# A change to a kernel

A Trainium2 kernel in raw Bass. Each change is traced through the code before it is run; then its result is given, and at the end why.

## The inputs

From the reference program:

~~~python
kernel_name = 'mk_seq_postln_d1_jaxref_r8_995574'
_drawn_inputs = setup_inputs
def setup_inputs(seed: int=0):
    np.random.seed(seed)
    _w = jnp.asarray
    def _L0_attn_setup():
        import jax, jax.numpy as jnp
        import numpy as np
        B, S, DM = (2, 256, 256)
        H, KVH, HD = (16, 4, 128)
        REP = H // KVH
        ROPE_BASE = 10000.0
        EPS = 1e-06
        def _rope_tables(seq_len, dim):
            inv_freq = 1.0 / ROPE_BASE ** (jnp.arange(0, dim, 2, dtype=jnp.float32) / dim)
            t = jnp.arange(seq_len, dtype=jnp.float32)
            freqs = jnp.outer(t, inv_freq)
            emb = jnp.concatenate([freqs, freqs], -1)
            return (jnp.cos(emb), jnp.sin(emb))
        def _rotate_half(x):
            d = x.shape[-1] // 2
            return jnp.concatenate([-x[..., d:], x[..., :d]], axis=-1)
        key = jax.random.key(seed)
        k0, k1, k2, k3, k4 = jax.random.split(key, 5)
        w = lambda k, o, i: jax.random.normal(k, (o, i), jnp.float32) * (1.0 / np.sqrt(i))
        return {'x': jax.random.normal(k0, (B, S, DM), jnp.float32), 'Wq': w(k1, H * HD, DM), 'Wk': w(k2, KVH * HD, DM), 'Wv': w(k3, KVH * HD, DM), 'Wo': w(k4, DM, H * HD)}
    _L0_attn_in = _L0_attn_setup()
    def _L0_ffn_setup():
        import jax, jax.numpy as jnp
        import numpy as np
        D_MODEL = 256
        HIDDEN = int(2 * D_MODEL * 4 / 3)
        def ternary_quant(w):
            s = jnp.mean(jnp.abs(w))
            q = jnp.clip(jnp.round(w / s), -1.0, 1.0) * s
            return w + jax.lax.stop_gradient(q - w)
        key = jax.random.key(seed)
        k0, k1, k2, k3 = jax.random.split(key, 4)
        x = jax.random.normal(k0, (4, 512, D_MODEL), dtype=jnp.float32)
        std_in = 1.0 / np.sqrt(D_MODEL)
        std_h = 1.0 / np.sqrt(HIDDEN)
        w1 = jax.random.uniform(k1, (HIDDEN, D_MODEL), jnp.float32, -std_in, std_in)
        w3 = jax.random.uniform(k2, (HIDDEN, D_MODEL), jnp.float32, -std_in, std_in)
        w2 = jax.random.uniform(k3, (D_MODEL, HIDDEN), jnp.float32, -std_h, std_h)
        return {'x': x, 'w1': w1, 'w3': w3, 'w2': w2}
    _L0_ffn_in = _L0_ffn_setup()
    _d = {'L0_attn_x': _L0_attn_in['x'], 'L0_attn_Wq': _L0_attn_in['Wq'], 'L0_attn_Wk': _L0_attn_in['Wk'], 'L0_attn_Wv': _L0_attn_in['Wv'], 'L0_attn_Wo': _L0_attn_in['Wo'], 'L0_ffn_w1': _L0_ffn_in['w1'], 'L0_ffn_w3': _L0_ffn_in['w3'], 'L0_ffn_w2': _L0_ffn_in['w2']}
    _x0 = _d['L0_attn_x']
    _d['L0_attn_x'] = jax.random.normal(jax.random.fold_in(jax.random.key(seed), 1), (1, 1024, 256), dtype=_x0.dtype)
    del _x0
    return _d
def setup_inputs(seed=0):
    import zlib
    import numpy as np
    out = dict(_drawn_inputs(seed))
    spreads = {}
    factors = {}
    for name, (base, spread) in spreads.items():
        noise = np.random.default_rng([zlib.crc32(name.encode()), seed]).standard_normal(out[name].shape)
        drawn = base * np.exp(spread * noise) if base else spread * noise
        out[name] = jnp.asarray(drawn.astype(out[name].dtype))
    for name, factor in factors.items():
        out[name] = (out[name] * factor).astype(out[name].dtype)
    return out
~~~

## The kernel

This version passes the check below. Parts that the changes do not touch are left out, as marked.

~~~python
from contextlib import ExitStack
import numpy as np
import concourse.bass as bass
from concourse import mybir
P = 128
F32 = mybir.dt.float32
F32R = mybir.dt.float32r
ALU = mybir.AluOpType
ACT = mybir.ActivationFunctionType
S, DM = 1024, 256
HEADS, KV_HEADS, HD = 16, 4, 128
REP = HEADS // KV_HEADS
HIDDEN = int(2 * DM * 4 / 3)
ROPE_BASE = 10000.0
DEN_EPS = 1e-6
LN_EPS = 1e-5
CHUNKS = S // P
KT = DM // P
GROUPS = KV_HEADS
GW = REP * HD
VW = HD + 1
VS = HD + 2
HALF = HD // 2
HALVES = 2
HALF_S = S // HALVES
TILES = HALF_S // P
HC = -(-HIDDEN // P)
HW = HIDDEN // HC + 1
HID = [min(HW, HIDDEN - j * HW) for j in range(HC)]
ROPE_W = HALF + HD
PIECE = KT * GW
LOOP = 4
FFN_LOOP = 12
class Stage:
    def __init__(self, sem, per, whole):
# ... lines 36 to 41 stand in the diff
            return ctx.enter_context(nc.sbuf_tensor(name, shape, dt))
        def sem(name):
            return ctx.enter_context(nc.semaphore(name))
        def stage(name, per=1, whole=LOOP):
            return Stage(sem(name), per, whole)
# ... lines 47 to 50 left out
        x_all = sb("x_all", [P, CHUNKS, DM])
        xt_all = sb("xt_all", [P, KT, S])
        raw = sb("raw", [P, 3 * PIECE])
        w_hi = sb("w_hi", [P, KT * 6 * GW], F32R)
# ... lines 55 to 57 left out
        N1, N2 = KT * HIDDEN, HC * DM
        raw_ffn = sb("raw_ffn", [P, 2 * N1 + N2])
        raw1 = raw_ffn[:, 0:N1]
        raw3 = raw_ffn[:, N1:2 * N1]
        raw2 = raw_ffn[:, 2 * N1:]
        waste = raw[:, 0:N2]
# ... lines 64 to 94 left out
        neg_half = sb("neg_half", [P, TILES])
        x1t_hi = sb("x1t_hi", [P, KT, S], F32R)
        x1t_lo = sb("x1t_lo", [P, KT, S], F32R)
        mv2 = sb("mv2", [P, TILES, 2])
        stats2 = sb("stats2", [P, TILES, 6])
        veps2 = sb("veps2", [P, TILES])
        rstd2 = sb("rstd2", [P, TILES])
        shift2 = sb("shift2", [P, TILES])
        ones = sb("ones", [P, P])
        wsum = sb("wsum", [P, 4])
        scale = sb("scale", [P, 12])
# ... lines 106 to 111 stand in the diff
        w_lo_u = w_lo[:, :].rearrange("p (u k n) -> p u k n", u=6, k=KT)
        tanh_h = [rc[0], rc[1]]
        gate_a = rs[0]
        gate = [rs[1], k_rot]
        ps = ctx.enter_context(nc.psum_tensor("ps", [P, 8, 512], F32))
        proj_ps = [ps[:, 0, :], ps[:, 1, :]]
        turn_ps = ps[:, 2, :]
        score_ps = ps[:, 3, :]
        o_ps = ps[:, 4:6, 0:2 * VS].rearrange("p b (h w) -> p b h w", w=VS)
# ... lines 121 to 128 stand in the diff
        s_xt = sem("other_xt_loaded")
        s_x = sem("x_loaded")
        s_w = [sem(f"weight_slot_loaded{i}") for i in range(len(slots))]
# ... lines 132 to 140 left out
        p_q = stage("q_projected", GROUPS)
# ... lines 142 to 150 left out
        a_q = stage("q_exp_relu", GROUPS)
# ... lines 152 to 156 left out
        a_x1 = stage("x1_high_split")
        a_abs = sem("w1_w2_summed")
        v_x = stage("x_low_split")
        v_kr = stage("k_multiplied")
        v_qr = stage("q_multiplied", GROUPS)
# ... lines 162 to 164 left out
        v_pr = stage("probs_ready", GROUPS)
# ... lines 166 to 169 left out
        v_al = stage("attn_low_split", GROUPS)
        v_y = stage("residual_added")
        v_bs = stage("stats_ready")
        v_mv = stage("mean_ready")
        v_ve = stage("variance_ready")
        v_x1 = stage("x1_ready")
# ... lines 176 to 182 stand in the diff
        g_ql = stage("q_low_split", GROUPS)
        g_rs = stage("rstd_ready")
        g_x1 = stage("x1_kept")
        f_h = stage("h1_h3_ready", HC, FFN_LOOP)
        f_y = stage("y2_added", HC, FFN_LOOP)
        f_th = stage("tanh_ready", HC, FFN_LOOP)
        f_gh = stage("gate_high_split", HC, FFN_LOOP)
        f_a = stage("gate_silu_ready", HC, FFN_LOOP)
        f_g = stage("gate_ready", HC, FFN_LOOP)
        f_gl = stage("gate_low_split", HC, FFN_LOOP)
# ... lines 193 to 201 stand in the diff
        H0, H1 = 0, FFN_LOOP
        def start_at_one_round(eng, *stages):
            for st in stages:
# ... lines 205 to 212 stand in the diff
        IN_SLOT = [["k", 0], ["v", 1], [2], [3]]
        ROTATED_IN_SLOT = [["k", 0], [1], [2], [3]]
# ... lines 215 to 217 left out
        for u in UNITS:
            src = wd[u] if u in wd else wq_t[:, u * GW:(u + 1) * GW]
# ... lines 220 to 236 left out
                eng.wait_ge(v_wlo, BY_DVE.index(i) + 1)
        def bank(u):
# ... lines 239 to 244 stand in the diff
        block = ctx.enter_context(nc.Block())
        @block.sync
        def _(sp):
            xt_src = x_t.rearrange("(k p) s -> p k s", p=P)
            early = 2 * P + ROPE_W
            def wait_used(i):
                wait_low_split(sp, i)
                if i < NU:
                    st = {"k": p_k, "v": p_v}.get(UNITS[i], p_q)
                    sp.wait_ge(st.sem, st.done(0, 0 if st is not p_q else UNITS[i]))
# ... lines 255 to 267 left out
            sp.dma_start(x_all[:, :, :], x_seq.rearrange("(c p) d -> p c d", p=P)).then_inc(s_x, 16)
# ... lines 269 to 271 left out
            sp.dma_start(raw1.rearrange(kn, k=KT), w1_t.rearrange("(k p) n -> p k n", p=P)).then_inc(s_w1, 16)
            sp.dma_start(raw3.rearrange(kn, k=KT), w3_t.rearrange("(k p) n -> p k n", p=P)).then_inc(s_w3, 16)
            full = (HC - 1) * HW
            sp.dma_start(raw2[0:HW, 0:(HC - 1) * DM].rearrange("p (j n) -> p j n", n=DM),
                         w2_t[0:full, :].rearrange("(j p) n -> p j n", p=HW)).then_inc(s_w2, 16)
            sp.dma_start(raw2[0:HID[-1], (HC - 1) * DM:], w2_t[full:HIDDEN, :]).then_inc(s_w2, 16)
            for half in (H0, H1):
                for s in range(TILES):
                    sp.wait_ge(f_o.sem, f_o.done(half, s))
                    row = half // FFN_LOOP * TILES + s
                    sp.dma_start(out[row * P:(row + 1) * P, :], x_all[:, row, :]).then_inc(s_out, 16)
            sp.wait_ge(s_out, 16 * CHUNKS)
        @block.tensor
        def _(pe):
            start_at_one_round(pe, p_k, p_v, p_q, p_qt, p_kt, p_sc, p_o, p_at, p_y, p_x1t, f_h, f_y)
            def project(c, u):
                if u == "k":
                    pe.wait_ge(a_x.sem, a_x.done(c))
                    pe.wait_ge(v_x.sem, v_x.done(c))
                    pe.wait_ge(v_qr.sem, v_qr.done(c - LOOP, 2))
                elif u == 0:
                    pe.wait_ge(v_qr.sem, v_qr.done(c, -1))
                elif u == "v":
                    pe.wait_ge(v_kr.sem, v_kr.done(c))
                elif u == 1:
                    pe.wait_ge(v_qr.sem, v_qr.done(c, 0))
                elif u == 2:
                    pe.wait_ge(a_v.sem, a_v.done(c))
                else:
                    pe.wait_ge(v_qr.sem, v_qr.done(c, 1))
# ... lines 302 to 308 left out
            def project_first(i):
# ... lines 310 to 313 left out
                elif u == 1:
                    pe.wait_ge(v_qr.sem, v_qr.done(0, 0))
                elif u == 2:
                    pe.wait_ge(a_v.sem, a_v.done(0))
                elif u == 3:
                    pe.wait_ge(v_qr.sem, v_qr.done(0, 1))
# ... lines 320 to 323 left out
            def turn_q(c, g, first=False):
# ... lines 325 to 329 left out
                else:
                    pe.wait_ge(a_q.sem, a_q.done(c, g - 1))
# ... lines 332 to 335 left out
            def turn_k(c, par, first=False):
                pe.wait_ge(v_kf.sem, v_kf.done(c))
                pe.wait_ge(a_q.sem, a_q.done(c, 0 if first else -1))
                for g in range(GROUPS):
                    last = nc.tensor.transpose(turn_ps[:, g * P:(g + 1) * P],
                                               kf[par][:, g * HD:(g + 1) * HD], ident)
                ends(last, p_kt)
            def scores(c, g, par):
# ... lines 344 to 347 left out
                pe.wait_ge(v_pr.sem, v_pr.done(c, g - 1))
                parts = [(kt_lo, q_hi), (kt_hi, q_hi), (kt_hi, q_lo)]
                for n, (kp, qp) in enumerate(parts):
                    last = nc.tensor.matmul(score_ps, kp[par][:, g * P:(g + 1) * P], qp[:, :],
                                            start=(n == 0), stop=(n == 2))
                ends(last, p_sc)
            def attend(c, g, par, no_state=False, last_chunk=False):
                pe.wait_ge(v_pr.sem, v_pr.done(c, g))
# ... lines 356 to 359 left out
                for h in range(REP):
                    o = o_ps[:, h // 2, h % 2, 0:VW]
                    last = nc.tensor.matmul(o, probs[:, h * P:(h + 1) * P], v1[par][:, g, 0:VW],
                                            start=True, stop=no_state)
                    if not no_state:
                        last = nc.tensor.matmul(o, qf[g % 2][:, h * P:(h + 1) * P], state[:, g, 0:VW],
                                                start=False, stop=True)
                if not last_chunk:
                    last = nc.tensor.matmul(upd_ps, kf[par][:, g * HD:(g + 1) * HD],
                                            v1[par][:, g, 0:VW], start=True, stop=True)
                ends(last, p_o)
# ... lines 371 to 377 stand in the diff
                                               attn[:, h * HD:(h + 1) * HD], ident)
                ends(last, p_at)
            def out_project(c, g):
                pe.wait_ge(v_al.sem, v_al.done(c, g))
                if g == 0:
                    pe.wait_ge(v_y.sem, v_y.done(c, -1))
                for h in range(REP):
                    hh = g * REP + h
                    parts = [(at_lo, wo_hi), (at_hi, wo_hi), (at_hi, wo_lo)]
                    for n, (ap, wp) in enumerate(parts):
                        last = nc.tensor.matmul(y_ps, ap[:, h * P:(h + 1) * P], wp[:, hh, :],
                                                start=(hh == 0 and n == 0),
                                                stop=(hh == HEADS - 1 and n == 2))
                if g == GROUPS - 1:
                    ends(last, p_y)
# ... lines 393 to 403 stand in the diff
                at = half // FFN_LOOP * HALF_S
                n = HID[j]
                for T, dst in zip((T1, T3), h_ps[pair]):
                    for k in range(KT):
                        for m, xp in enumerate([x1t_lo, x1t_hi]):
                            last = nc.tensor.matmul(dst[0:n, :], T[:, k, j * HW:j * HW + n],
                                                    xp[:, k, at:at + HALF_S],
# ... lines 411 to 423 stand in the diff
                if not first:
                    turn_attn(*before(c, g))
# ... lines 426 to 453 left out
            pe.wait_ge(a_abs, 3)
            pe.wait_ge(v_abs, 1)
            pe.wait_ge(v_pr.sem, v_pr.done(0, 3))
            nc.tensor.matmul(score_ps[:, 0:4], ones[:, :], wsum[:, :], start=True, stop=True).then_inc(p_sum, 1)
            pe.wait_ge(v_scale, 2)
# ... lines 459 to 463 left out
            for g in range(GROUPS):
                if g < GROUPS - 1:
# ... lines 466 to 492 stand in the diff
            turn_x1(C7)
            down(H0, HC - 2)
            down(H0, HC - 1)
# ... lines 496 to 506 stand in the diff
                    pe.wait_ge(f_r.sem, f_r.done(H0, TILES - 1))
                if j >= 2:
                    down(H1, j - 2)
            down(H1, HC - 2)
            down(H1, HC - 1)
        @block.scalar
        def _(act):
            start_at_one_round(act, a_x, a_q, a_qh, a_k, a_kt, a_v, a_at, a_x1, f_th, f_gh, f_o)
            def copy(out_ap, in_ap):
                return nc.scalar.activation(out_ap, in_ap, ACT.Copy)
            def split_x(c):
                if c is not LOOP:
                    act.wait_ge(p_q.sem, p_q.done(c, -1))
                ends(copy(xc_hi[:, :, :], xt_all[:, :, rows_of(c)]), a_x)
            def split_weight(i):
                act.wait_ge(s_w[i % len(slots)], 16 * (i // len(slots) + 1))
                copy(split_piece(i)[0], raw_piece(i)).then_inc(s_whi, 1)
# ... lines 524 to 540 left out
            def copy_v(c, par):
                act.wait_ge(p_v.sem, p_v.done(c))
                act.wait_ge(p_o.sem, p_o.done(c - 2 * LOOP, GROUPS - 1))
                ends(copy(v1[par][:, :, 0:HD], bank("v").rearrange("p (g d) -> p g d", g=GROUPS)), a_v)
            def split_kt(c, par):
                act.wait_ge(p_kt.sem, p_kt.done(c))
                ends(copy(kt_hi[par][:, :], turn_ps), a_kt)
            def split_attn(c, g):
                act.wait_ge(p_at.sem, p_at.done(c, g))
# ... lines 550 to 557 stand in the diff
                    split_x(c + LOOP)
                q_parts(*nxt)
# ... lines 560 to 571 left out
            def sum_w1():
# ... lines 573 to 576 left out
                nc.scalar.activation(waste[:, 0:N1], raw1, ACT.Abs, accum_out=wsum[:, 0:1]).then_inc(a_abs, 1)
            def sum_w2():
                full, p, q = (HC - 1) * DM, HID[0], HID[-1]
                act.wait_ge(s_w2, 32)
                act.wait_ge(a_abs, 1)
                nc.scalar.activation(waste[0:p, 0:full], raw2[0:p, 0:full], ACT.Abs,
                                     accum_out=wsum[0:p, 2:3]).then_inc(a_abs, 1)
                act.wait_ge(a_abs, 2)
                nc.scalar.activation(waste[0:q, full:N2], raw2[0:q, full:N2], ACT.Abs,
                                     accum_out=wsum[0:q, 3:4]).then_inc(a_abs, 1)
            def tanh(half, j, pair):
                n = HID[j]
                act.wait_ge(f_h.sem, f_h.done(half, j))
                if j >= 2:
                    act.wait_ge(f_a.sem, f_a.done(half, j - 2))
                ends(nc.scalar.activation(tanh_h[j % 2][0:n, :], h_ps[pair][0][0:n, :], ACT.Tanh,
                                          scale=scale[0:n, 6:7]), f_th)
            def split_gate(half, j):
                n = HID[j]
                act.wait_ge(f_g.sem, f_g.done(half, j))
# ... lines 597 to 608 stand in the diff
            k_parts(0)
            copy_v(0, 0)
# ... lines 611 to 632 left out
            for g in range(GROUPS):
# ... lines 634 to 638 left out
                if g == 1:
                    act.wait_ge(g_q.sem, g_q.done(C7, 3))
# ... lines 641 to 668 stand in the diff
                               v_al, v_y, v_bs, v_mv, v_ve, v_x1, v_xl, f_a, f_g, f_gl, f_r, f_bs,
                               f_mv, f_ve, f_nb)
            def split_x(c):
                dve.wait_ge(a_x.sem, a_x.done(c))
                ends(nc.vector.tensor_tensor(xc_lo[:, :, :], xt_all[:, :, rows_of(c)],
                                             xc_hi[:, :, :].bitcast(F32), ALU.subtract), v_x)
            def split_weight(i):
                hi, lo = split_piece(i)
                dve.wait_ge(s_whi, i + 1)
                nc.vector.tensor_tensor(lo, raw_piece(i), hi.bitcast(F32), ALU.subtract).then_inc(v_wlo, 1)
            def rotate(c, u):
# ... lines 680 to 683 left out
                else:
                    dve.wait_ge(p_q.sem, p_q.done(c, u))
# ... lines 686 to 691 left out
                src = bank(u).rearrange("p (a e) -> p a e", e=HALF)
# ... lines 693 to 696 left out
                last = nc.vector.tensor_tensor(rs[b][:, :].rearrange(halves, t=2, e=HALF),
# ... lines 698 to 709 left out
            def make_qf(c, g):
                dve.wait_ge(a_q.sem, a_q.done(c, g))
# ... lines 712 to 722 left out
            def normalise(c, g, last_chunk=False):
                dve.wait_ge(p_o.sem, p_o.done(c, g))
                ends(nc.vector.tensor_scalar(den[:, :].rearrange("p (b h) -> p b h", b=2),
                                             o_ps[:, :, :, HD], DEN_EPS, None, ALU.add), v_de)
                if not last_chunk:
                    ends(nc.vector.tensor_tensor(state[:, g, 0:VW], upd_ps, state[:, g, 0:VW],
                                                 ALU.add), v_st)
                dve.wait_ge(v_de.sem, v_de.done(c, g))
                ends(nc.vector.reciprocal(rden[:, :], den[:, :]), v_rden)
                dve.wait_ge(v_rden.sem, v_rden.done(c, g))
                dve.wait_ge(p_at.sem, p_at.done(c, g - 1))
                rb = rden[:, :].rearrange("p (b h) -> p b h", b=2).unsqueeze(3).to_broadcast([P, 2, 2, HD])
                ends(nc.vector.tensor_tensor(attn[:, :].rearrange("p (b h d) -> p b h d", b=2, h=2),
                                             o_ps[:, :, :, 0:HD], rb, ALU.mult), v_at)
            def split_attn(c, g):
# ... lines 738 to 748 stand in the diff
                ends(nc.vector.bn_aggr(mv[:, :], stats[:, :]), v_mv)
                dve.wait_ge(v_mv.sem, v_mv.done(c))
                ends(nc.vector.tensor_scalar(veps[:, :], mv[:, 1:2], LN_EPS, None, ALU.add), v_ve)
            def make_x1(c):
                dve.wait_ge(g_rs.sem, g_rs.done(c))
                dve.wait_ge(p_x1t.sem, p_x1t.done(c, -1))
                dve.wait_ge(g_x1.sem, g_x1.done(c, -1))
                ends(nc.vector.tensor_scalar(x1c[:, :], res[:, :], mv[:, 0:1], rstd[:, :],
# ... lines 757 to 764 stand in the diff
                dve.wait_ge(s_set, 2)
                nc.vector.tensor_reduce(wsum[:, 1:2], raw3, mybir.AxisListType.X, ALU.add,
                                        apply_absolute_value=True).then_inc(v_abs, 1)
            def slot(c, g, par, first=False, x1=True, weights=(), sum_weights=False):
# ... lines 769 to 783 left out
                    rotate(c + LOOP, u)
                if g == 2:
# ... lines 786 to 808 stand in the diff
                if j:
                    dve.wait_ge(f_g.sem, f_g.done(half, j - 1))
                ends(nc.vector.scalar_tensor_tensor(gate_a[0:n, :], tanh_h[j % 2][0:n, :], 1.0,
                                                    h_ps[pair][0][0:n, :], ALU.add, ALU.mult), f_a)
# ... lines 813 to 839 stand in the diff
            nc.vector.memset(ones[:, :], 1.0)
            nc.vector.memset(neg_half[:, :], -0.5).then_inc(s_set, 1)
# ... lines 842 to 868 left out
            nc.vector.tensor_scalar(scale[:, 0:3], score_ps[:, 0:3], inv, None, ALU.mult).then_inc(v_scale, 1)
            dve.wait_ge(v_scale, 1)
            nc.vector.scalar_tensor_tensor(scale[:, 2:3], score_ps[:, 3:4], inv, scale[:, 2:3],
                                           ALU.mult, ALU.add).then_inc(v_scale, 1)
            dve.wait_ge(v_scale, 2)
            nc.vector.tensor_scalar(scale[:, 3:6], scale[:, 0:3], 0.5, None, ALU.mult)
            nc.vector.tensor_scalar(scale[:, 8:11], scale[:, 0:3], -0.5, None, ALU.mult)
            nc.vector.tensor_scalar(scale[:, 6:7], scale[:, 0:1], 0.5, None, ALU.mult)
            nc.vector.tensor_scalar(scale[:, 7:8], scale[:, 0:1], scale[:, 1:2], 0.5, ALU.mult,
                                    ALU.mult).then_inc(v_scale, 1)
            with dve.Fori(LOOP, C7 - 2 * LOOP + 1, 2 * LOOP) as c:
                for g in range(GROUPS):
# ... lines 881 to 944 stand in the diff
            def split_weight(i):
                hi, lo = split_piece(i)
                pool.wait_ge(s_whi, i + 1)
                nc.gpsimd.tensor_tensor(lo, raw_piece(i), hi.bitcast(F32), ALU.subtract).then_inc(g_wlo, 1)
            def add_rotation(c, u):
                b = PRODUCTS[u]
                if u == "k":
                    pool.wait_ge(v_kr.sem, v_kr.done(c))
                    pool.wait_ge(a_k.sem, a_k.done(c, -1))
                    dst, st = k_rot, g_k
                else:
                    pool.wait_ge(v_qr.sem, v_qr.done(c, u))
                    pool.wait_ge(p_qt.sem, p_qt.done(c - LOOP, u))
                    dst, st = q_rot[u], g_q
                ends(nc.gpsimd.tensor_tensor(dst[:, :], rc[b][:, :], rs[b][:, :], ALU.add), st)
            def q_low(c, g):
                pool.wait_ge(a_qh.sem, a_qh.done(c, g))
                ends(nc.gpsimd.tensor_tensor(q_lo[:, :], qf[g % 2][:, :], q_hi[:, :].bitcast(F32),
                                             ALU.subtract), g_ql)
            def power(c):
                pool.wait_ge(v_ve.sem, v_ve.done(c))
                ends(nc.gpsimd.tensor_tensor(rstd[:, :], veps[:, :], neg_half[:, 0:1], ALU.pow), g_rs)
            def keep_x1(c):
# ... lines 968 to 973 stand in the diff
                    add_rotation(c + LOOP, u)
                if g == 0 and not first:
# ... lines 976 to 987 left out
            slot(0, 1, x1=False)
            split_weight(8)
# ... lines 990 to 1012 stand in the diff
    angle = np.outer(np.arange(S, dtype=np.float32), inv_freq).astype(np.float32)
    cos, sin = np.cos(angle), np.sin(angle)
# ... lines 1015 to 1037 left out
~~~

## The check

Each version is built for the chip and then run in the instruction-level simulator with its race detector on. The run must end, and the outputs must be finite and agree with the reference within bounds. A version can fail by a data race, a semaphore race, a deadlock, NaN or inf, wrong values, a read of memory that it has not written, or a refusal by the build. The simulator fills memory that was never written with NaN and refuses most reads of bytes that still belong to an earlier tile.

## Change 1, to the kernel above

~~~diff
--- before.py
+++ after.py
@@ -36,6 +36,8 @@
         self.sem, self.step, self.whole = sem, whole // per, whole
     def done(self, base, k=0):
         return base + self.whole + (k + 1) * self.step
+    def part_done(self, base, k, part):
+        return base + self.whole + k * self.step + (part + 1) * (self.step // 2)
 def build(nc, x_seq, x_t, wq_t, wk_t, wv_t, wo_t, w1_t, w3_t, w2_t, tables, out):
     with ExitStack() as ctx:
         def sb(name, shape, dt=F32):
@@ -106,6 +108,8 @@
         T1 = w_hi[:, 0:N1].rearrange("p (k n) -> p k n", k=KT)
         T3 = w_hi[:, N1:2 * N1].rearrange("p (k n) -> p k n", k=KT)
         T2 = w_hi[:, 2 * N1:2 * N1 + N2].rearrange("p (j n) -> p j n", j=HC)
+        below1, below2 = waste[:, 0:N1], waste[:, 0:N2]
+        below3 = w_hi[:, 2 * N1 + N2:3 * N1 + N2]
         g_hi = w_lo[:, 0:HC * HALF_S].rearrange("p (j n) -> p j n", j=HC)
         g_lo = w_lo[:, HC * HALF_S:2 * HC * HALF_S].rearrange("p (j n) -> p j n", j=HC)
         w_hi_u = w_hi[:, :].rearrange("p (u k n) -> p u k n", u=6, k=KT)
@@ -121,8 +125,9 @@
         upd_ps = ps[:, 4, 2 * VS:2 * VS + VW]
         at_ps = ps[:, 6, :]
         y_ps = ps[:, 7, 0:DM]
-        h_ps = [(ps[:, 0, :], ps[:, 1, :]), (ps[:, 6, :], ps[:, 7, :])]
-        y2_ps = [ps[:, b, 0:DM] for b in (4, 5, 2, 3)]
+        h_ps = [(ps[:, 0, :], ps[:, 1, :]), (ps[:, 2, :], ps[:, 3, :])]
+        y2_ps = [ps[:, b, 0:DM] for b in (4, 5, 6, 7)]
+        last_x1t_ps = ps[:, 0, 0:DM]
         s_const = sem("first_tables_loaded")
         s_rope = sem("other_tables_loaded")
         s_xt0 = sem("first_xt_loaded")
@@ -176,7 +181,7 @@
         v_xl = stage("x1_low_split")
         v_abs = sem("w3_summed")
         v_scale = sem("weight_scales_ready")
-        v_neg = sem("below_ready")
+        g_neg = sem("below_ready")
         v_t = sem("ternary_ready")
         g_k = stage("k_rotated")
         g_q = stage("q_rotated", GROUPS)
@@ -193,9 +198,9 @@
         f_r = stage("y2_residual_added", TILES, FFN_LOOP)
         f_bs = stage("y2_stats_ready", TILES, FFN_LOOP)
         f_mv = stage("y2_mean_ready", TILES, FFN_LOOP)
-        f_ve = stage("y2_variance_ready", 1, FFN_LOOP)
-        f_rs = stage("y2_rstd_ready", 1, FFN_LOOP)
-        f_nb = stage("y2_shift_ready", 1, FFN_LOOP)
+        f_ve = stage("y2_variance_ready", 2, FFN_LOOP)
+        f_rs = stage("y2_rstd_ready", 2, FFN_LOOP)
+        f_nb = stage("y2_shift_ready", 2, FFN_LOOP)
         f_o = stage("out_ready", TILES, FFN_LOOP)
         s_out = sem("out_stored")
         C6, C7 = (CHUNKS - 2) * LOOP, (CHUNKS - 1) * LOOP
@@ -205,8 +210,8 @@
                 eng.sem_inc(st.sem, st.whole)
         def skip_first_chunk(eng, *stages):
             start_at_one_round(eng, *stages)
-        def ends(inst, st):
-            inst.then_inc(st.sem, st.step)
+        def ends(inst, st, parts=1):
+            inst.then_inc(st.sem, st.step // parts)
         def before(c, g):
             return (c, g - 1) if g else (c - LOOP, GROUPS - 1)
         UNITS = ["k", 0, "v", 1, 2, 3]
@@ -239,6 +244,7 @@
             return proj_ps[UNITS.index(u) % 2]
         def rows_of(c):
             return bass.ds(c * (P // LOOP), P)
+        PARTS = [slice(0, HALF_S // 2), slice(HALF_S // 2, HALF_S)]
         def r2(half, s):
             b = [kf[0], kf[1], probs, attn][half // FFN_LOOP * 2 + s // 2]
             return b[:, (s % 2) * DM:(s % 2 + 1) * DM]
@@ -371,7 +377,7 @@
             def turn_attn(c, g):
                 pe.wait_ge(v_at.sem, v_at.done(c, g))
                 pe.wait_ge(v_al.sem, v_al.done(c, g - 1))
-                if g == 1:
+                if g == (2 if c is C7 else 1):
                     pe.wait_ge(v_xl.sem, v_xl.done(c - LOOP))
                 for h in range(REP):
                     last = nc.tensor.transpose(at_ps[:, h * P:(h + 1) * P],
@@ -393,11 +399,12 @@
             def turn_x1(c):
                 pe.wait_ge(v_x1.sem, v_x1.done(c))
                 if c is C7:
-                    pe.wait_ge(v_al.sem, v_al.done(c, GROUPS - 1))
+                    pe.wait_ge(f_g.sem, f_g.done(H0, HC - 2))
                 else:
-                    pe.wait_ge(v_al.sem, v_al.done(c + LOOP, 0))
+                    pe.wait_ge(v_al.sem, v_al.done(c + LOOP, 1 if c is C6 else 0))
+                dst = last_x1t_ps if c is C7 else at_ps
                 for k in range(KT):
-                    last = nc.tensor.transpose(at_ps[:, k * P:(k + 1) * P],
+                    last = nc.tensor.transpose(dst[:, k * P:(k + 1) * P],
                                                x1c[:, k * P:(k + 1) * P], ident)
                 ends(last, p_x1t)
             def hidden(half, j, pair):
@@ -411,13 +418,20 @@
                                                     start=(k == 0 and m == 0), stop=(k == KT - 1 and m == 1))
                 ends(last, f_h)
             def down(half, j):
-                pe.wait_ge(f_gl.sem, f_gl.done(half, j))
+                in_parts = (half, j) == (H1, HC - 1)
+                if not in_parts:
+                    pe.wait_ge(f_gl.sem, f_gl.done(half, j))
                 n = HID[j]
                 for s in range(TILES):
-                    for m, gp in enumerate([g_lo, g_hi]):
+                    if in_parts and s % 2 == 0:
+                        pe.wait_ge(f_gl.sem, f_gl.part_done(half, j, s // 2))
+                    for m, gp in enumerate([g_hi, g_lo]):
                         last = nc.tensor.matmul(y2_ps[s], gp[0:n, j, s * P:(s + 1) * P], T2[0:n, j, :],
                                                 start=(j == 0 and m == 0), stop=(j == HC - 1 and m == 1))
-                ends(last, f_y)
+                    if in_parts and s % 2:
+                        ends(last, f_y, 2)
+                if not in_parts:
+                    ends(last, f_y)
             def slot(c, g, par, first=False, x1=True, new_w=(), new_wo=()):
                 turn_q(c, g + 1) if g < GROUPS - 1 else turn_q(c + LOOP, 0)
                 scores(c, g, par)
@@ -466,27 +480,29 @@
                     turn_q(C7, g + 1)
                 scores(C7, g, 1)
                 turn_attn(*before(C7, g))
+                if g == 1:
+                    pe.wait_ge(v_t, 2)
+                    pe.wait_ge(v_qr.sem, v_qr.done(C7, 3))
+                elif g:
+                    pe.wait_ge(f_g.sem, f_g.done(H0, g - 2))
                 if g:
-                    pe.wait_ge(f_g.sem, f_g.done(H0, g - 2))
                     hidden(H0, g - 1, 0)
+                if g == 2:
+                    turn_x1(C6)
                 attend(C7, g, 1, last_chunk=True)
                 out_project(*before(C7, g))
-                if g == 0:
-                    pe.wait_ge(v_t, 2)
-                    pe.wait_ge(v_qr.sem, v_qr.done(C7, 3))
-                if g == 1:
-                    turn_x1(C6)
+            pe.wait_ge(a_q.sem, a_q.done(C7, 3))
+            pe.wait_ge(v_pr.sem, v_pr.done(C7, 3))
+            hidden(H0, 3, 1)
+            turn_attn(C7, GROUPS - 1)
             pe.wait_ge(f_g.sem, f_g.done(H0, 2))
-            hidden(H0, 3, 0)
-            turn_attn(C7, GROUPS - 1)
-            pe.wait_ge(f_g.sem, f_g.done(H0, 3))
             hidden(H0, 4, 0)
             out_project(C7, GROUPS - 1)
-            pe.wait_ge(f_g.sem, f_g.done(H0, 4))
-            hidden(H0, 5, 0)
-            pe.wait_ge(a_q.sem, a_q.done(C7, 3))
-            pe.wait_ge(v_pr.sem, v_pr.done(C7, 3))
+            pe.wait_ge(f_g.sem, f_g.done(H0, 3))
+            hidden(H0, 5, 1)
+            pe.wait_ge(v_al.sem, v_al.done(C7, 3))
             pe.wait_ge(v_at.sem, v_at.done(C7, 3))
+            pe.wait_ge(v_y.sem, v_y.done(C7))
             pe.wait_ge(v_t, 4)
             for j in range(HC - 2):
                 down(H0, j)
@@ -496,11 +512,9 @@
             pe.wait_ge(a_x1.sem, a_x1.done(C7))
             pe.wait_ge(v_xl.sem, v_xl.done(C7))
             for j in range(HC):
-                if j == 0:
+                if j == 1:
                     pe.wait_ge(f_g.sem, f_g.done(H0, HC - 1))
-                elif j == 1:
-                    pe.wait_ge(v_y.sem, v_y.done(C7))
-                else:
+                elif j:
                     pe.wait_ge(f_g.sem, f_g.done(H1, j - 2))
                 hidden(H1, j, j % 2)
                 if j == 2:
@@ -550,8 +564,8 @@
                 ends(copy(at_hi[:, :], at_ps), a_at)
             def split_x1(c):
                 act.wait_ge(p_x1t.sem, p_x1t.done(c))
-                ends(copy(x1t_hi[:, :, rows_of(c)],
-                          at_ps[:, 0:DM].rearrange("p (k s) -> p k s", k=KT)), a_x1)
+                src = last_x1t_ps if c is C7 else at_ps[:, 0:DM]
+                ends(copy(x1t_hi[:, :, rows_of(c)], src.rearrange("p (k s) -> p k s", k=KT)), a_x1)
             def slot(c, g, par, first=False, x1=True, sum_weights=False):
                 nxt = (c, g + 1) if g < GROUPS - 1 else (c + LOOP, 0)
                 if g == 0 and not first:
@@ -597,12 +611,16 @@
                 if half == H1:
                     act.wait_ge(f_y.sem, f_y.done(H0, j))
                 ends(copy(g_hi[0:n, j, :], gate[j % 2][0:n, :]), f_gh)
-            def normalise(half):
-                act.wait_ge(f_nb.sem, f_nb.done(half))
-                for s in range(TILES):
-                    row = half // FFN_LOOP * TILES + s
-                    ends(nc.scalar.activation(x_all[:, row, :], r2(half, s), ACT.Identity,
-                                              bias=shift2[:, s:s + 1], scale=rstd2[:, s:s + 1]), f_o)
+            def split_last_gate(part):
+                n, cols = HID[-1], PARTS[part]
+                act.wait_ge(f_g.sem, f_g.part_done(H1, HC - 1, part))
+                act.wait_ge(f_y.sem, f_y.done(H0, HC - 1))
+                ends(copy(g_hi[0:n, HC - 1, cols], gate[(HC - 1) % 2][0:n, cols]), f_gh, 2)
+            def normalise(half, s):
+                act.wait_ge(f_nb.sem, f_nb.done(half, 1 if half == H0 else s // 2))
+                row = half // FFN_LOOP * TILES + s
+                ends(nc.scalar.activation(x_all[:, row, :], r2(half, s), ACT.Identity,
+                                          bias=shift2[:, s:s + 1], scale=rstd2[:, s:s + 1]), f_o)
             skip_first_chunk(act, a_x)
             for i in range(4):
                 split_weight(i)
@@ -641,28 +659,35 @@
                     act.wait_ge(v_scale, 3)
                 if g:
                     tanh(H0, g - 1, 0)
-                if g == 1:
+                if g == 2:
                     split_x1(C6)
                 if g:
                     split_gate(H0, g - 1)
-            tanh(H0, 3, 0)
+            tanh(H0, 3, 1)
             split_attn(C7, GROUPS - 1)
             split_gate(H0, 3)
             tanh(H0, 4, 0)
             split_gate(H0, 4)
-            tanh(H0, 5, 0)
+            tanh(H0, 5, 1)
             split_gate(H0, 5)
             split_x1(C7)
-            for j in range(HC):
+            for j in range(HC - 1):
                 if j <= 1:
                     act.wait_ge(f_a.sem, f_a.done(H0, HC - 2 + j))
                 tanh(H1, j, j % 2)
                 if j >= 1:
                     split_gate(H1, j - 1)
-                if j == 4:
-                    normalise(H0)
-            split_gate(H1, HC - 1)
-            normalise(H1)
+                if j == HC - 2:
+                    normalise(H0, 0)
+                    normalise(H0, 1)
+            tanh(H1, HC - 1, (HC - 1) % 2)
+            split_gate(H1, HC - 2)
+            for part in range(2):
+                split_last_gate(part)
+            for s in (2, 3):
+                normalise(H0, s)
+            for s in (0, 1):
+                normalise(H1, s)
         @block.vector
         def _(dve):
             start_at_one_round(dve, v_x, v_kr, v_qr, v_kf, v_kt, v_qf, v_pr, v_rden, v_de, v_at, v_st,
@@ -738,11 +763,12 @@
                 dve.wait_ge(a_at.sem, a_at.done(c, g))
                 ends(nc.vector.tensor_tensor(at_lo[:, :], at_ps, at_hi[:, :].bitcast(F32),
                                              ALU.subtract), v_al)
-            def residual_stats(c):
+            def residual(c):
                 dve.wait_ge(p_y.sem, p_y.done(c))
                 ends(nc.vector.tensor_tensor(res[:, :].rearrange("p (a d) -> p a d", a=1),
                                              y_ps.rearrange("p (a d) -> p a d", a=1),
                                              x_all[:, bass.ds(c // LOOP, 1), :], ALU.add), v_y)
+            def row_stats(c):
                 dve.wait_ge(v_y.sem, v_y.done(c))
                 ends(nc.vector.bn_stats(stats[:, :], res[:, :]), v_bs)
                 dve.wait_ge(v_bs.sem, v_bs.done(c))
@@ -757,8 +783,9 @@
                                              ALU.subtract, ALU.mult), v_x1)
             def split_x1(c):
                 dve.wait_ge(a_x1.sem, a_x1.done(c))
+                src = last_x1t_ps if c is C7 else at_ps[:, 0:DM]
                 ends(nc.vector.tensor_tensor(x1t_lo[:, :, rows_of(c)],
-                                             at_ps[:, 0:DM].rearrange("p (k s) -> p k s", k=KT),
+                                             src.rearrange("p (k s) -> p k s", k=KT),
                                              x1t_hi[:, :, rows_of(c)].bitcast(F32), ALU.subtract), v_xl)
             def sum_w3():
                 dve.wait_ge(s_w3, 16)
@@ -786,23 +813,24 @@
                     split_kt(c + LOOP, 1 - par)
                 normalise(c, g)
                 if g == 0 and not first:
-                    residual_stats(c - LOOP)
+                    residual(c - LOOP)
+                    row_stats(c - LOOP)
                 if g == 1 and x1:
                     split_x1(c - LOOP)
-            def ternary(n, w, t, s):
-                p, width = w.shape
-                if n:
-                    dve.wait_ge(v_t, n)
-                nc.vector.tensor_scalar(waste[0:p, 0:width], w, scale[0:p, 8 + s:9 + s], None,
-                                        ALU.is_lt).then_inc(v_neg, 1)
-                dve.wait_ge(v_neg, n + 1)
-                nc.vector.scalar_tensor_tensor(t, w, scale[0:p, 3 + s:4 + s], waste[0:p, 0:width],
+            def ternary(n, w, t, s, below):
+                dve.wait_ge(g_neg, n)
+                nc.vector.scalar_tensor_tensor(t, w, scale[0:w.shape[0], 3 + s:4 + s], below,
                                                ALU.is_gt, ALU.subtract).then_inc(v_t, 1)
             def gate_low(half, j):
                 n = HID[j]
                 dve.wait_ge(f_gh.sem, f_gh.done(half, j))
                 ends(nc.vector.tensor_tensor(g_lo[0:n, j, :], gate[j % 2][0:n, :],
                                              g_hi[0:n, j, :].bitcast(F32), ALU.subtract), f_gl)
+            def last_gate_low(part):
+                n, j, cols = HID[-1], HC - 1, PARTS[part]
+                dve.wait_ge(f_gh.sem, f_gh.part_done(H1, j, part))
+                ends(nc.vector.tensor_tensor(g_lo[0:n, j, cols], gate[j % 2][0:n, cols],
+                                             g_hi[0:n, j, cols].bitcast(F32), ALU.subtract), f_gl, 2)
             def silu_part(half, j, pair):
                 n = HID[j]
                 dve.wait_ge(f_th.sem, f_th.done(half, j))
@@ -813,27 +841,44 @@
             def make_gate(half, j, pair):
                 n = HID[j]
                 dve.wait_ge(f_a.sem, f_a.done(half, j))
+                if j >= 2 and half == H0:
+                    dve.wait_ge(f_gl.sem, f_gl.done(half, j - 2))
                 ends(nc.vector.scalar_tensor_tensor(gate[j % 2][0:n, :], gate_a[0:n, :], scale[0:n, 7:8],
                                                     h_ps[pair][1][0:n, :], ALU.mult, ALU.mult), f_g)
-            def residual2(half):
-                dve.wait_ge(f_y.sem, f_y.done(half, HC - 1))
-                for s in range(TILES):
+            def last_silu_part(part):
+                n, j, cols = HID[-1], HC - 1, PARTS[part]
+                dve.wait_ge(f_th.sem, f_th.done(H1, j))
+                dve.wait_ge(f_g.sem, f_g.done(H1, j - 1))
+                ends(nc.vector.scalar_tensor_tensor(gate_a[0:n, cols], tanh_h[j % 2][0:n, cols], 1.0,
+                                                    h_ps[j % 2][0][0:n, cols], ALU.add, ALU.mult), f_a, 2)
+            def last_make_gate(part):
+                n, j, cols = HID[-1], HC - 1, PARTS[part]
+                dve.wait_ge(f_a.sem, f_a.part_done(H1, j, part))
+                ends(nc.vector.scalar_tensor_tensor(gate[j % 2][0:n, cols], gate_a[0:n, cols],
+                                                    scale[0:n, 7:8], h_ps[j % 2][1][0:n, cols],
+                                                    ALU.mult, ALU.mult), f_g, 2)
+            def residual2(half, tiles):
+                for s in tiles:
                     row = half // FFN_LOOP * TILES + s
                     ends(nc.vector.scalar_tensor_tensor(r2(half, s), y2_ps[s], scale[:, 2:3],
                                                         x_all[:, row, :], ALU.mult, ALU.add), f_r)
-            def stats_of_tiles(half):
-                for s in range(TILES):
+            def stats_of_tiles(half, tiles, parts):
+                for s in tiles:
                     dve.wait_ge(f_r.sem, f_r.done(half, s))
                     ends(nc.vector.bn_stats(stats2[:, s, :], r2(half, s)), f_bs)
-                for s in range(TILES):
+                for s in tiles:
                     dve.wait_ge(f_bs.sem, f_bs.done(half, s))
                     ends(nc.vector.bn_aggr(mv2[:, s, :], stats2[:, s, :]), f_mv)
-                dve.wait_ge(f_mv.sem, f_mv.done(half, TILES - 1))
-                ends(nc.vector.tensor_scalar(veps2[:, :], mv2[:, :, 1], LN_EPS, None, ALU.add), f_ve)
-            def shifts(half):
-                dve.wait_ge(f_rs.sem, f_rs.done(half))
-                ends(nc.vector.scalar_tensor_tensor(shift2[:, :], mv2[:, :, 0], -1.0, rstd2[:, :],
-                                                    ALU.mult, ALU.mult), f_nb)
+                dve.wait_ge(f_mv.sem, f_mv.done(half, tiles[-1]))
+                at = slice(tiles[0], tiles[-1] + 1)
+                last = nc.vector.tensor_scalar(veps2[:, at], mv2[:, at, 1], LN_EPS, None, ALU.add)
+                last.then_inc(f_ve.sem, f_ve.step * parts)
+            def shifts(half, tiles, parts):
+                dve.wait_ge(f_rs.sem, f_rs.done(half, tiles[-1] // 2))
+                at = slice(tiles[0], tiles[-1] + 1)
+                last = nc.vector.scalar_tensor_tensor(shift2[:, at], mv2[:, at, 0], -1.0, rstd2[:, at],
+                                                      ALU.mult, ALU.mult)
+                last.then_inc(f_nb.sem, f_nb.step * parts)
             for par in range(2):
                 nc.vector.memset(v1[par][:, :, HD:VS], 1.0)
             nc.vector.memset(state[:, :, :], 0.0)
@@ -881,64 +926,78 @@
                     slot(c, g, 1)
                 for g in range(GROUPS):
                     slot(c + LOOP, g, 0)
-            dve.wait_ge(v_scale, 3)
-            dve.wait_ge(a_abs, 3)
-            ternary(0, raw1, w_hi[:, 0:N1], 0)
             full, at2 = (HC - 1) * DM, 2 * N1
+            q = HID[-1]
             for g in range(GROUPS):
                 mask(C7, g)
                 split_attn(*before(C7, g))
-                if g == 1:
-                    make_x1(C6)
                 if g < GROUPS - 1:
                     make_qf(C7, g + 1)
+                if g == 0:
+                    dve.wait_ge(p_q.sem, p_q.done(C7, 3))
+                    ternary(1, raw1, w_hi[:, 0:N1], 0, below1)
+                if g == 1:
+                    row_stats(C6)
                 if g:
                     silu_part(H0, g - 1, 0)
                     make_gate(H0, g - 1, 0)
-                if g == 0:
-                    ternary(1, raw3, w_hi[:, N1:2 * N1], 1)
+                if g == 2:
+                    split_x1(C6)
                 normalise(C7, g, last_chunk=True)
                 if g == 0:
-                    residual_stats(C6)
+                    residual(C6)
+                    ternary(2, raw3, w_hi[:, N1:2 * N1], 1, below3.bitcast(F32))
                 if g == 1:
-                    split_x1(C6)
-                if g:
-                    gate_low(H0, g - 1)
-                if g == 1:
-                    ternary(2, raw2[0:HW, 0:full], w_hi[0:HW, at2:at2 + full], 2)
-                    ternary(3, raw2[0:HID[-1], full:N2], w_hi[0:HID[-1], at2 + full:at2 + N2], 2)
-            silu_part(H0, 3, 0)
-            make_gate(H0, 3, 0)
+                    make_x1(C6)
+                if g == 2:
+                    ternary(3, raw2[0:HW, 0:full], w_hi[0:HW, at2:at2 + full], 2, below2[0:HW, 0:full])
+                    ternary(4, raw2[0:q, full:N2], w_hi[0:q, at2 + full:at2 + N2], 2, below2[0:q, full:N2])
+            silu_part(H0, 3, 1)
+            make_gate(H0, 3, 1)
             split_attn(C7, GROUPS - 1)
-            gate_low(H0, 3)
             silu_part(H0, 4, 0)
             make_gate(H0, 4, 0)
-            residual_stats(C7)
-            gate_low(H0, 4)
-            silu_part(H0, 5, 0)
-            make_gate(H0, 5, 0)
+            residual(C7)
+            row_stats(C7)
+            silu_part(H0, 5, 1)
+            make_gate(H0, 5, 1)
             make_x1(C7)
-            gate_low(H0, 5)
             split_x1(C7)
-            for j in range(HC):
+            everything, first_two, last_two = range(TILES), (0, 1), (2, 3)
+            for j in range(HC - 1):
                 if j == 0:
+                    dve.wait_ge(g_x1.sem, g_x1.done(C7))
+                    dve.wait_ge(f_y.sem, f_y.done(H0, HC - 1))
+                    residual2(H0, everything)
                     dve.wait_ge(f_g.sem, f_g.done(H0, HC - 1))
                 silu_part(H1, j, j % 2)
+                if j == 0:
+                    dve.wait_ge(f_gl.sem, f_gl.done(H0, HC - 1))
+                make_gate(H1, j, j % 2)
                 if j >= 1:
                     gate_low(H1, j - 1)
-                make_gate(H1, j, j % 2)
                 if j == 0:
-                    dve.wait_ge(g_x1.sem, g_x1.done(C7))
-                    residual2(H0)
-                if j == 2:
-                    stats_of_tiles(H0)
-                if j == 3:
-                    shifts(H0)
-            gate_low(H1, HC - 1)
-            residual2(H1)
-            stats_of_tiles(H1)
+                    stats_of_tiles(H0, everything, 2)
+                if j == 1:
+                    shifts(H0, everything, 2)
+            for part in range(2):
+                last_silu_part(part)
+                last_make_gate(part)
+                if part == 0:
+                    gate_low(H1, HC - 2)
+            for part in range(2):
+                last_gate_low(part)
             dve.wait_ge(f_o.sem, f_o.done(H0, TILES - 1))
-            shifts(H1)
+            for part, tiles in enumerate((first_two, last_two)):
+                dve.wait_ge(f_y.sem, f_y.part_done(H1, HC - 1, part))
+                residual2(H1, tiles)
+                stats_of_tiles(H1, tiles, 1)
+            shifts(H1, first_two, 1)
+            dve.wait_ge(f_rs.sem, f_rs.done(H1, 1))
+            dve.wait_ge(f_o.sem, f_o.done(H1, 1))
+            for s in last_two:
+                ends(nc.vector.tensor_scalar(x_all[:, TILES + s, :], r2(H1, s), mv2[:, s, 0:1],
+                                             rstd2[:, s:s + 1], ALU.subtract, ALU.mult), f_o)
         @block.gpsimd
         def _(pool):
             start_at_one_round(pool, g_k, g_q, g_ql, g_rs, g_x1, f_rs)
@@ -968,6 +1027,14 @@
                 pool.wait_ge(v_x1.sem, v_x1.done(c))
                 ends(nc.gpsimd.tensor_copy(x_all[:, bass.ds(c // LOOP, 1), :],
                                            x1c[:, :].rearrange("p (a d) -> p a d", a=1)), g_x1)
+            def below(w, out, s, n):
+                nc.gpsimd.tensor_scalar(out, w, scale[0:w.shape[0], 8 + s:9 + s], None,
+                                        ALU.is_lt).then_inc(g_neg, 1)
+            def gate_low(j):
+                n = HID[j]
+                pool.wait_ge(f_gh.sem, f_gh.done(H0, j))
+                ends(nc.gpsimd.tensor_tensor(g_lo[0:n, j, :], gate[j % 2][0:n, :],
+                                             g_hi[0:n, j, :].bitcast(F32), ALU.subtract), f_gl)
             def slot(c, g, first=False, x1=True):
                 q_low(c, g + 1) if g < GROUPS - 1 else q_low(c + LOOP, 0)
                 for u in ROTATED_IN_SLOT[g]:
@@ -990,23 +1057,39 @@
             slot(0, 2)
             split_weight(9)
             slot(0, 3)
+            pool.wait_ge(v_scale, 3)
+            pool.wait_ge(a_abs, 3)
+            below(raw1, below1, 0, 1)
             with pool.Fori(LOOP, C7 - 2 * LOOP + 1, 2 * LOOP) as c:
                 for g in range(GROUPS):
                     slot(c, g)
                 for g in range(GROUPS):
                     slot(c + LOOP, g)
+            pool.wait_ge(p_q.sem, p_q.done(C7, 3))
+            below(raw3, below3, 1, 2)
             q_low(C7, 1)
+            q_low(C7, 2)
             power(C6)
-            q_low(C7, 2)
+            pool.wait_ge(v_t, 1)
+            full, q = (HC - 1) * DM, HID[-1]
+            below(raw2[0:HW, 0:full], below2[0:HW, 0:full], 2, 3)
             keep_x1(C6)
             q_low(C7, 3)
+            below(raw2[0:q, full:N2], below2[0:q, full:N2], 2, 4)
+            for j in range(4):
+                gate_low(j)
             power(C7)
+            gate_low(4)
             keep_x1(C7)
-            for half in (H0, H1):
-                pool.wait_ge(f_ve.sem, f_ve.done(half))
-                if half == H1:
-                    pool.wait_ge(f_o.sem, f_o.done(H0, TILES - 1))
-                ends(nc.gpsimd.tensor_tensor(rstd2[:, :], veps2[:, :], neg_half[:, :], ALU.pow), f_rs)
+            gate_low(5)
+            pool.wait_ge(f_ve.sem, f_ve.done(H0, 1))
+            nc.gpsimd.tensor_tensor(rstd2[:, :], veps2[:, :], neg_half[:, :],
+                                    ALU.pow).then_inc(f_rs.sem, 2 * f_rs.step)
+            pool.wait_ge(f_o.sem, f_o.done(H0, TILES - 1))
+            for part in range(2):
+                pool.wait_ge(f_ve.sem, f_ve.done(H1, part))
+                at = slice(2 * part, 2 * part + 2)
+                ends(nc.gpsimd.tensor_tensor(rstd2[:, at], veps2[:, at], neg_half[:, at], ALU.pow), f_rs)
 def shape_tables():
     dim = np.arange(0, HD, 2, dtype=np.float32)
     inv_freq = (np.float32(1.0) / np.float32(ROPE_BASE) ** (dim / np.float32(HD))).astype(np.float32)
~~~

### Trace

1. Hunks in order.
- `part_done` and `ends(..., parts)`: half-step counts.
- `below1`, `below2` in `waste` (`raw`); `below3` in `w_hi`, F32R.
- `h_ps[1]` to banks 2, 3; `y2_ps` to banks 4 to 7; `last_x1t_ps` bank 0.
- `v_neg` becomes `g_neg`; `f_ve`, `f_rs`, `f_nb` get step 6.
- TensorE: `turn_x1(C6)` moves to g=2, `turn_x1(C7)` to bank 0; `down` in parts; tail waits rearranged.
- ScalarE: `split_last_gate`, `normalise` per tile.
- VectorE: `residual` split from `row_stats`; `ternary` reads `below`; part-wise last gate; H1 tiles 2, 3 normalised here, incrementing `f_o`.
- GpSimd: new `below`, `gate_low` for H0, `rstd2` in parts.

2. Constants. HC=6, HW=114, HID[-1]=112, N1=1364, N2=1536, C6=24, C7=28. Step 2 for `f_h`…`f_gl`, 3 for `f_r`, `f_o`, 6 for `f_ve`. `part_done(H1,5,0)`=12+12+10+1=35, part 1 gives 36=`done(H1,5)`. `below3` spans columns 4264 to 5628 of 6144; T2 ends at 4264. In bounds and disjoint.

3. Legality. GpSimd `below` and `gate_low` touch SBUF only. F32R outputs from GpSimd exist already in `split_weight`; `tensor_scalar` with `is_lt` and a pointer scalar on GpSimd is new, and the Trainium skill does not say whether it is refused.

4. `below(raw1, below1)` writes `raw[:, 0:1364]` after `v_scale>=3` and `a_abs>=3`. The Abs writes to `waste` precede `a_abs` 3. It sits before GpSimd's loop; `v_scale` 3 is raised before VectorE's loop and `p_sum` needs `a_abs` 3. What VectorE waits on in lines 842 to 868 is left out, so a cycle there cannot be judged. `below2` overwrites `below1` after `pool.wait_ge(v_t, 1)`, which is `ternary(1)` complete. `ternary(n)` waits `g_neg>=n`, single producer. Closed.

5. `w_hi` reuse. `ternary(1)` and `below3` both follow `p_q.done(C7, 3)`, the last projection; q(C7,3) is projected in the slots of C6 (`rotate(c + LOOP, u)`), so it arrives without the tail. GpSimd `below3` precedes `q_low(C7,1)`; it needs nothing from the tail.

6. Tail deadlock, first part. TensorE g=1 waits `v_t>=2`: `ternary(2)` at VectorE g=0 after `residual(C6)`, which needs `out_project(C6,3)` at TensorE g=0. Available. GpSimd `power(C6)` needs `row_stats(C6)` at VectorE g=1, after `mask(C7,1)` and `make_qf(C7,2)`; `q_low(C7,2)` needs only that `make_qf` and a ScalarE copy. `make_x1(C6)` at end of g=1 needs `power(C6)`. `q_low(C7,3)` follows `keep_x1(C6)`, and `scores(C7,3)` comes later. `make_gate(H0,2)` at g=3 waits `f_gl.done(H0,0)`: GpSimd `gate_low(0)` after `q_low(C7,3)`, which needs `make_qf(C7,3)` at g=2. No cycle.

7. `at_ps` with `turn_x1(C6)` at g=2. It waits `v_al.done(C7,1)`: VectorE `split_attn(C7,1)` at g=2, after `turn_attn(C7,1)`. The next writer, `turn_attn(C7,2)`, waits `v_xl.done(C6)` by the new `g == 2` test. `c is C7` holds for small integers. Bank 6 is ordered.

8. Banks 2, 3 for `hidden(H0,3,1)`: `a_q.done(C7,3)` and `v_pr.done(C7,3)` close `turn_ps` and `score_ps`. `hidden(H0,5,1)` waits `f_g.done(H0,3)`. `down(H0,0)` on banks 4 to 7 waits `v_at`, `v_al` of (C7,3) and `v_y.done(C7)`; `v_al` implies `a_at`. `turn_x1(C7)` in bank 0 waits `f_g.done(H0,4)`; `hidden(H1,0,0)` follows `a_x1`, `v_xl` of C7, which also cover bank 1 through `make_gate(H0,4)`. Closed.

9. `f_gl` has two producers. GpSimd raises it 12 to 24 for H0. VectorE's first increment after the starting 12, `gate_low(H1,0)`, is after `dve.wait_ge(f_gl.sem, f_gl.done(H0, HC - 1))`=24. Ordered.

10. `gate[j % 2]` in H0: `make_gate` waits `f_gl.done(j-2)`, which implies the ScalarE read. In H1 the order is now `make_gate(H1,j)`, then `gate_low(H1,j-1)`. `make_gate(H1,2)` overwrites `gate[0]`, read by `gate_low(H1,0)` in trip 1. Between them sit `shifts` and `silu_part(H1,2)`. `make_gate` waits `f_a.done(H1,2)`, the completion of a later VectorE instruction than the read; the Trainium skill's page "PSUM — Partial Sum Buffer" gives VectorE a strict FIFO queue. The ScalarE read is covered by the `f_gh` wait in `gate_low`. `last_make_gate(0)` follows `gate_low(H1,3)` likewise behind `f_a`=35. Closed on that basis.

11. `r2(H0)` is `kf[0]`, `kf[1]`; `r2(H1)` is `probs`, `attn`; long free. `residual2(H0)` waits `g_x1.done(C7)` and `f_y`=24. `down(H1,0)` follows `f_r.done(H0,3)`. `tanh_h` reuse at H1 j≤1 keeps its `f_a` waits. `last_silu_part(1)` writes other columns than part 0.

12. `f_y` in parts. `down(H1,5)` increments 1 on the last matmul of s=1 and s=3; that same page says matmuls complete in program order. `residual2(H1,(0,1))` reads banks 4, 5 while TensorE writes 6, 7. Distinct banks.

13. Statistics. H0: `f_ve`, `f_rs`, `f_nb` go 12 to 24; `done(H0,1)`=24. H1: 30, 36. VectorE waits `f_o.done(H0,3)`=24 before H1 statistics; GpSimd waits the same before rewriting `rstd2`. ScalarE `normalise(H0,2..3)` follows `split_last_gate`, which needs only `f_g` 35, 36, raised earlier on VectorE. `mv2` rewrite after `shifts(H0)` is ordered through `f_nb` and `f_o`. `veps2` rewrite follows via `f_rs`. `rstd2[:, 2:4]` written while ScalarE reads columns 0, 1: disjoint.

14. `f_o`: ScalarE 15 to 24, then 27, 30 after `f_nb`=30; VectorE waits 30, then 33, 36. SP waits 27, 30, 33, 36. The two VectorE increments are in order. `x_all` rows 6, 7 were read by `residual2`, ordered by `f_r`. The final `tensor_scalar` has two fp32 pointer scalars, as `make_x1`.

15. `res`, `mv`: `residual(C7)` overwrites `res` after `make_x1(C6)`, ordered via `p_x1t` and `p_y`. `make_x1(C7)` waits `g_x1` of C6. `x1c` is fine. `out_project(C7,0)` waits `v_y` of C6, raised at g=0.

16. `g_hi`, `g_lo` in `w_lo`: writes follow `f_g`, after `p_q.done(C7,3)`. H1 writes wait `f_y.done(H0,j)`. Swapping `[g_hi, g_lo]` changes only summation order.

17. `below1` and `raw` weight slots: `raw_piece` reads by the splits, including GpSimd `split_weight(8)`, versus `waste`: ScalarE's Abs already wrote the same columns behind waits in lines 573 to 576, left out; `below1` follows through `a_abs`. `below2` part 4 writes columns 1280 to 1536, overlapping nothing of part 3, after `v_t>=1`.

18. Weighing. No printed line shows an unordered access, count mismatch or cycle. The riskiest new accesses are the H1 overwrite of `gate[0]`, closed by `dve.wait_ge(f_a.sem, f_a.done(half, j))`, and the shared `f_o`, closed by `f_o.done(H1, 1)`. The open points are the GpSimd comparison and the early `v_scale` wait. The forecast is a pass.

Verdict before the run: it passes the check (chance of passing: 62 in 100).

### Result

The version passed the check.

## Why change 1 passed

A near version failed with a data race:

~~~text
PsumBankConflict: PSUM bank conflict (core 0): DVE READ(ps) and the earlier Activation READ(ps) both use PSUM bank 2, partitions 0-31, and nothing orders them: the earlier instruction is Activation instruction #213 and engine DVE is only synchronized with Activation instructions through #212.
Prior Instruction I-1666 : ACT Activation wait:S[gate_silu_ready]>=32 out=[dt.float32@rope_cos1_set+256:[[512, 112], [1, 256]]] in=[dt.float32@ps_set+1280:[[4096, 112], [1, 256]], 0, dt.float32@scale_set+6:[[12, 112], [1, 1]], 0] func=ActivationFunctionType.Tanh  update:S[tanh_ready]++1
[cut]
~~~

From that version to this one:

~~~diff
--- before.py
+++ after.py
@@ -599,11 +599,11 @@
                 nc.scalar.activation(waste[0:q, full:N2], raw2[0:q, full:N2], ACT.Abs,
                                      accum_out=wsum[0:q, 3:4]).then_inc(a_abs, 1)
-            def tanh(half, j, pair, cols=slice(0, HALF_S), parts=1):
+            def tanh(half, j, pair):
                 n = HID[j]
                 act.wait_ge(f_h.sem, f_h.done(half, j))
                 if j >= 2:
                     act.wait_ge(f_a.sem, f_a.done(half, j - 2))
-                ends(nc.scalar.activation(tanh_h[j % 2][0:n, cols], h_ps[pair][0][0:n, cols], ACT.Tanh,
-                                          scale=scale[0:n, 6:7]), f_th, parts)
+                ends(nc.scalar.activation(tanh_h[j % 2][0:n, :], h_ps[pair][0][0:n, :], ACT.Tanh,
+                                          scale=scale[0:n, 6:7]), f_th)
             def split_gate(half, j):
                 n = HID[j]
@@ -681,6 +681,5 @@
                     normalise(H0, 0)
                     normalise(H0, 1)
-            for part in range(2):
-                tanh(H1, HC - 1, (HC - 1) % 2, PARTS[part], 2)
+            tanh(H1, HC - 1, (HC - 1) % 2)
             split_gate(H1, HC - 2)
             for part in range(2):
@@ -849,5 +848,5 @@
             def last_silu_part(part):
                 n, j, cols = HID[-1], HC - 1, PARTS[part]
-                dve.wait_ge(f_th.sem, f_th.part_done(H1, j, part))
+                dve.wait_ge(f_th.sem, f_th.done(H1, j))
                 dve.wait_ge(f_g.sem, f_g.done(H1, j - 1))
                 ends(nc.vector.scalar_tensor_tensor(gate_a[0:n, cols], tanh_h[j % 2][0:n, cols], 1.0,
~~~

The tightest place is PSUM bank 2, which the change makes `h_ps[1][0]`. For j=5 of H1, ScalarE's `tanh` and VectorE's `last_silu_part` both read it.

The rule comes from the Trainium skill's page "PSUM — Partial Sum Buffer": two engines on one bank and quadrant collide, even read against read and at disjoint columns. The message agrees with it.

The line that keeps them apart is `dve.wait_ge(f_th.sem, f_th.done(H1, j))`, value 12+12+6·2=36. One `tanh` over all 512 columns raises `tanh_ready` from 34 to 36, so ScalarE has finished with bank 2 before VectorE reads either part.

The near version ran `tanh` in two parts and waited on `f_th.part_done(H1, j, part)`, which is 35 for part 0. The prior instruction I-1666 is part 1:
- Its input `ps_set+1280` is 2·512+256.
- It covers 112 partitions, which is `HID[-1]`.
- It increments `tanh_ready` by 1.
- Its wait of 32 is `f_a.done(H1, 3)`.

The VectorE instruction is cut from the message. It is likely `last_silu_part(0)`, reading columns 0 to 256 after Activation #212 only, while #213 reads columns 256 to 512.

`last_make_gate` can stay in parts because it reads bank 3, which `tanh` does not read. Behaviour on the chip: not run.

The trace in hindsight. No step checked bank 2 between `tanh` and `last_silu_part`. Step 11 compared only that function's SBUF output columns, and step 18 ranked other accesses riskiest. Steps 7, 8, 12 and 14 carried the forecast.

Step 13 is false twice:
- "needs only `f_g` 35, 36": `split_last_gate` also waits `f_y.done(H0, HC - 1)`=24.
- "H1: 30, 36": `f_nb` stops at 30, since `shifts(H1, ...)` runs once.

Steps 3, 4, 5 and 17 rested on left-out lines, and "long free" in step 11 was a guess.

The pass settles, for the build and simulator, that GpSimd's `is_lt` is accepted and that the early `v_scale` wait forms no cycle.

To carry over. When a stage that reads PSUM is split into column parts with half-step semaphore counts, list every engine that touches that bank, readers included, and check that the consumer's wait covers the other engine's last access to the bank and quadrant, not only to its own columns.
